# Start-up PSUM layout of the folded weight products and the waits that guard them, in a hand-synchronised graph-attention kernel

A Trainium2 kernel in raw Bass, reviewed for correctness before it was run.

## The reference

~~~python
import numpy as np
import jax
import jax.numpy as jnp
def _softmax(x, axis=-1):
    return jax.nn.softmax(x, axis=axis)
def _gelu(x):
    return jax.nn.gelu(x, approximate=True)
def _silu(x):
    return jax.nn.silu(x)
def _sigmoid(x):
    return jax.nn.sigmoid(x)
def _layernorm(x, axis=-1, eps=1e-05):
    m = jnp.mean(x, axis=axis, keepdims=True)
    v = jnp.var(x, axis=axis, keepdims=True)
    return (x - m) / jnp.sqrt(v + eps)
def _scatter_add(tgt, idx, src, axis=0):
    return tgt.at[idx].add(src)
def _segment_sum(src, seg, n):
    return jax.ops.segment_sum(src, seg, n)
kernel_name = 'mk_adj_resnorm_d1_adj_r2_4f5836'
def setup_inputs(seed: int=0):
    np.random.seed(seed)
    _w = jnp.asarray
    def _rec_inputs():
        import jax
        import jax.numpy as jnp
        _gk = jax.random.key(seed)
        x = -0.0005207 + 1.001 * jax.random.normal(jax.random.fold_in(_gk, 1), (4096, 128), jnp.float32)
        _a = jax.random.bernoulli(jax.random.fold_in(_gk, 2), 0.000976562, (4096, 4096))
        _a = jnp.logical_or(_a, jnp.swapaxes(_a, -1, -2))
        _a = jnp.logical_or(_a, jnp.eye(4096, dtype=bool))
        adj = _a.astype(jnp.int32)
        return (x, adj)
    x, adj = _rec_inputs()
    def _L0_gnn_setup():
        import math
        import jax, jax.numpy as jnp
        import numpy as np
        N = 4096
        F_IN = 128
        F_OUT = 128
        key = jax.random.key(seed)
        ks = jax.random.split(key, 9)
        s = 1.0 / math.sqrt(F_IN)
        return {'x': jax.random.normal(ks[0], (N, F_IN), dtype=jnp.float32), 'adj': jax.random.randint(ks[1], (N, N), 0, 2, dtype=jnp.int32), 'Wq': jax.random.uniform(ks[2], (F_OUT, F_IN), jnp.float32, -s, s), 'bq': jax.random.uniform(ks[3], (F_OUT,), jnp.float32, -s, s), 'Wk': jax.random.uniform(ks[4], (F_OUT, F_IN), jnp.float32, -s, s), 'bk': jax.random.uniform(ks[5], (F_OUT,), jnp.float32, -s, s), 'Wv': jax.random.uniform(ks[6], (F_OUT, F_IN), jnp.float32, -s, s), 'bv': jax.random.uniform(ks[7], (F_OUT,), jnp.float32, -s, s)}
    _L0_gnn_all = _L0_gnn_setup()
    _L0_gnn_in = {k: v for k, v in _L0_gnn_all.items() if k in ('Wq', 'bq', 'Wk', 'bk', 'Wv', 'bv')}
    del _L0_gnn_all
    return {'x': x, 'adj': adj, 'L0_gnn_Wq': _L0_gnn_in['Wq'], 'L0_gnn_bq': _L0_gnn_in['bq'], 'L0_gnn_Wk': _L0_gnn_in['Wk'], 'L0_gnn_bk': _L0_gnn_in['bk'], 'L0_gnn_Wv': _L0_gnn_in['Wv'], 'L0_gnn_bv': _L0_gnn_in['bv']}
def reference(x, adj, L0_gnn_Wq, L0_gnn_bq, L0_gnn_Wk, L0_gnn_bk, L0_gnn_Wv, L0_gnn_bv):
    import jax
    import jax.numpy as jnp
    def _L0_gnn_ref(x, adj, Wq, bq, Wk, bk, Wv, bv):
        import math
        import jax, jax.numpy as jnp
        import numpy as np
        N = 4096
        F_IN = 128
        F_OUT = 128
        q = x @ Wq.T + bq
        k = x @ Wk.T + bk
        v = x @ Wv.T + bv
        d = q.shape[-1]
        scores = q @ k.T / jnp.sqrt(jnp.asarray(d, q.dtype))
        neg = jnp.asarray(-9000000000000000.0, scores.dtype)
        scores = jnp.where(adj > 0, scores, neg)
        attention = jax.nn.softmax(scores, axis=-1)
        att = attention @ v
        return jax.nn.elu(att)
    x = _layernorm(x + _L0_gnn_ref(x, adj, L0_gnn_Wq, L0_gnn_bq, L0_gnn_Wk, L0_gnn_bk, L0_gnn_Wv, L0_gnn_bv), axis=-1)
    return x
_drawn_inputs = setup_inputs
def setup_inputs(seed=0):
    import zlib
    import numpy as np
    out = dict(_drawn_inputs(seed))
    spreads = {}
    factors = {'L0_gnn_bq': 8.0, 'L0_gnn_bk': 8.0}
    for name, (base, spread) in spreads.items():
        noise = np.random.default_rng([zlib.crc32(name.encode()), seed]).standard_normal(out[name].shape)
        drawn = base * np.exp(spread * noise) if base else spread * noise
        out[name] = jnp.asarray(drawn.astype(out[name].dtype))
    for name, factor in factors.items():
        out[name] = (out[name] * factor).astype(out[name].dtype)
    return out
~~~

## The kernel before

This version failed with a data race:

~~~text
PsumBankConflict: PSUM bank conflict (core 0): PE WRITE(ps_scores1) and the earlier DVE READ(ps_scores1) both use PSUM bank 2, partitions 0-31, and nothing orders them: the earlier instruction is DVE instruction #3 and engine PE is only synchronized with DVE instructions through #2. Two engines may not access one 2048-byte PSUM bank within the same 32-partition quadrant at the same time, reads included and whether or not their bytes overlap (here partitions 0-127 on DVE and 0-127 on PE): the bank is one single-ported RAM per partition and the hardware does not arbitrate. On trn2 the NEFF runs to completion and NRT reports TRAINIUM_NC_ERROR_TYPE_PSUM_COLLISION (NRT_EXEC_COMPLETED_WITH_ERR, code 1004), a colliding read can return corrupted data and a colliding Activation or DVE write is mostly dropped; measured for every pairing of a PE write, an Activation read or write and a DVE read or write in one block, clean across quadrants and across banks. Order the two with a semaphore wait, or put them on different banks. (neuron-cc's scheduler fences such pairs, in a pass concourse does not run; Tile serializes the accesses to each PSUM bank.)
Prior Instruction I-982 : DVE TensorCopy out=[dt.float32@bq_k_set:[[1, 128], [1, 1]]] in=[dt.float32@ps_scores1_set+128:[[1024, 128], [1, 1]]]  update:S[fold_copied]++1
[cut]
~~~

Parts that the change does not touch are left out, as marked.

~~~python
import math
from contextlib import ExitStack
import concourse.bass as bass
from concourse import mybir
ALU = mybir.AluOpType
ACT = mybir.ActivationFunctionType
AX_X = mybir.AxisListType.X
F32 = mybir.dt.float32
F16 = mybir.dt.float16
I32 = mybir.dt.int32
P = 128
STEPS = 8
BANK = 512
PIECE = 2 * BANK
MASKED = -9000000000000000.0
EPS = 1e-5
LOG_P_SCALE = 15.0 * math.log(2.0)
DMA_COLS = (PIECE, PIECE)
BY_DMA = len(DMA_COLS)
FIRST_PE = sum(DMA_COLS) // BANK
PE_GROUPS = STEPS - FIRST_PE
T_AT = {4: 6, 5: 7, 6: 8, 7: 10}
PV_ORDER = (4, 5, 6, 0, 1, 7, 2, 3)
Q_AT = (4, 6, 8, 10, 11, 12, 13)
V_AT = (3, 3, 3, 4, 5, 6, 7, 8)
X_BY_DVE = (1, 2, 3)
X_FIRST = 6
X_AT = {6: 3, 7: 3}
POOL_OPS = 11
LOW_PARTS = 4
LAST_OPS = 9
WARM_UP = 12
X_CHUNKS = ((0, 1), (1, 2), (2, 3), (3, 4), (4, 6), (6, 8))
HAS_ATT, HAS_Y, HAS_MEAN = 2, 5, 6
def attention_kernel(nc, x, adj, wq, bq, wk, bk, wv, bv, out):
    N, D = x.shape
    TILES = N // P
    PIECES = N // PIECE
    BLOCKS = BANK // P
    SCALE = float(D) ** -0.5
    VW = 2 * D
    assert D == P and N == STEPS * BANK and TILES % 2 == 0
    with ExitStack() as ctx:
        def sb(name, shape, dt):
            return ctx.enter_context(nc.sbuf_tensor(name, shape, dt))
        def psum(name, shape):
            return ctx.enter_context(nc.psum_tensor(name, shape, F32))
        def sem(name):
            return ctx.enter_context(nc.semaphore(name))
        ps_scores = [psum(f"ps_scores{n}", [P, PIECE]) for n in range(2)]
        ps_t = [psum(f"ps_t{n}", [P, BANK]) for n in range(2)]
        ps_out = [psum(f"ps_out{n}", [P, BANK]) for n in range(2)]
        x_rows = sb("x_rows", [P, TILES, D], F32)
        x_t = sb("x_t", [P, N], F32)
# ... lines 55 to 59 left out
        row_w = sb("row_w", [P, D], F32)
        row_b = sb("row_b", [P, 1], F32)
        row_raw = sb("row_raw", [P, TILES], F32)
        row_bias = sb("row_bias", [P, TILES], F32)
        row_prod = sb("row_prod", [P, 2, BLOCKS, D], F32)
        b_cols = sb("b_cols", [P, 2], F32)
        bv_rows = sb("bv_rows", [P, D], F32)
        ident = sb("ident", [P, P], F32)
        q_hi = sb("q_hi", [P, N], F16)
        q_lo = sb("q_lo", [P, N], F16)
        k_hi = sb("k_hi", [P, N], F16)
        k_lo = sb("k_lo", [P, N], F16)
        v_parts = sb("v_parts", [P, TILES, VW], F16)
        v_sb = sb("v_sb", [P, 2, BLOCKS, D], F32)
        adj_sb = [sb(f"adj{n}", [P, N], I32) for n in range(2)]
        mask_sb = [a[:, :].bitcast(F32) for a in adj_sb]
        s_sb = [sb(f"scores{n}", [P, N], F32) for n in range(2)]
        max_parts = sb("max_parts", [P, 2, PIECES], F32)
        neg_max = sb("neg_max", [P, 2], F32)
        p_hi = sb("p_hi", [P, PE_GROUPS, BANK], F16)
        p_lo = sb("p_lo", [P, PE_GROUPS, BANK], F16)
        p_rows = [sb(f"p_rows{c}", [P, 2 * DMA_COLS[c]], F16) for c in range(BY_DMA)]
        p_turned = [[sb(f"p_turned{c}_{n}", [P, 2 * DMA_COLS[c] // P, P], F16) for n in range(2)] for c in range(BY_DMA)]
        max_raw = sb("max_raw", [P, 2], F32)
        max_log = sb("max_log", [P, 2], F32)
        max_full = sb("max_full", [P, 2], F32)
        p_sums = sb("p_sums", [P, 2, PIECES], F32)
        p_sum = sb("p_sum", [P, 2], F32)
        recip = sb("recip", [P, 2], F32)
        att2 = sb("att2", [P, 2, 2 * D], F32)
        att_sum = sb("att_sum", [P, 2, D], F32)
        att = sb("att", [P, 2, D], F32)
        neg = sb("neg", [P, 2, D], F32)
        pos = sb("pos", [P, 2, D], F32)
        exp_neg = sb("exp_neg", [P, 2, D], F32)
        res = sb("res", [P, 2, D], F32)
        y = sb("y", [P, 2, D], F32)
        act_junk = sb("act_junk", [P, D], F32)
        y_sum = sb("y_sum", [P, 2], F32)
        neg_mean = sb("neg_mean", [P, 2], F32)
        sq_sum = sb("sq_sum", [P, 2], F32)
        var = sb("var", [P, 2], F32)
        rstd = sb("rstd", [P, 2], F32)
        stat_consts = sb("stat_consts", [P, 5], F32)
        expm1 = sb("expm1", [P, 2, D], F32)
        var_eps = sb("var_eps", [P, 2], F32)
        centred = sb("centred", [P, 2, D], F32)
        y_out = sb("y_out", [P, 2, D], F32)
        moment_parts = sb("moment_parts", [P, 6], F32)
        moments = sb("moments", [P, 2], F32)
        w_in = sem("w_in")
        wv_in = sem("wv_in")
        b_in = sem("b_in")
        bv_in = sem("bv_in")
        x_in = [sem(f"x_in{n}") for n in range(len(X_CHUNKS))]
        consts_set = sem("consts_set")
        ident_set = sem("ident_set")
        wide_set = sem("wide_set")
        fold_ready = sem("fold_ready")
        fold_copied = sem("fold_copied")
        row_ready = sem("row_ready")
        row_copied = sem("row_copied")
        row_multiplied = sem("row_multiplied")
        row_done = sem("row_done")
        wvt_ready = sem("wvt_ready")
        wvt_copied = sem("wvt_copied")
        xt_ready = sem("xt_ready")
        xt_copied = sem("xt_copied")
        xt_copied_dve = sem("xt_copied_dve")
        k_hi_made = sem("k_hi_made")
        k_lo_made = sem("k_lo_made")
        proj_ready = sem("proj_ready")
        proj_hi = sem("proj_hi")
        proj_lo = sem("proj_lo")
        v_ready = sem("v_ready")
        v_copied = sem("v_copied")
        v_lo = sem("v_lo")
        adj_in = [[sem(f"adj_in{n}_{h}") for h in range(2)] for n in range(2)]
        mask_ready = sem("mask_ready")
        scores_ready = sem("scores_ready")
        masked_ready = sem("masked_ready")
        max_found = sem("max_found")
        log_added = sem("log_added")
        full_found = sem("full_found")
        max_ready = sem("max_ready")
        exp_done = sem("exp_done")
        pt_ready = sem("pt_ready")
        phi_ready = sem("phi_ready")
        plo_ready = sem("plo_ready")
        masking_begun = sem("masking_begun")
        turn_begun = sem("turn_begun")
        rows_hi = sem("rows_hi")
        rows_lo = sem("rows_lo")
        turned = [sem(f"turned{c}") for c in range(BY_DMA)]
        pv_done = sem("pv_done")
        psum_found = sem("psum_found")
        recip_ready = sem("recip_ready")
        att_ready = sem("att_ready")
        relu_ready = sem("relu_ready")
        expneg_ready = sem("expneg_ready")
        ysum_ready = sem("ysum_ready")
        sqsum_ready = sem("sqsum_ready")
        pool_done = sem("pool_done")
        late_done = [sem(f"late_done{n}") for n in range(2)]
        last_pt = sem("last_pt")
        last_hi_dve = sem("last_hi_dve")
        last_hi_act = sem("last_hi_act")
        last_plo = sem("last_plo")
        last_pv = sem("last_pv")
        last_done = sem("last_done")
        last_exp = sem("last_exp")
        last_rstd = sem("last_rstd")
        stored = [sem(f"stored{n}") for n in range(2)]
        x_tiled = x.rearrange("(t p) d -> p t d", p=P)
        adj_tiled = adj.rearrange("(t p) m -> t p m", p=P)
        out_tiled = out.rearrange("(t p) d -> t p d", p=P)
        ps_four = ps_t + ps_out
        def ps_xt(g):
            return ps_four[g if g < 4 else g % 2][:, :]
        ps_fold = ps_scores[1]
        FOLD, FOLD_B, WV, ROW, ROW_B = (slice(a, b) for a, b in ((0, D), (D, D + 1), (2 * D, 3 * D), (BANK, BANK + D),
                                                              (BANK + D, BANK + D + 1)))
        def ps_q(g):
            return ps_scores[0][:, BANK:PIECE] if g == 0 else ps_t[g % 2][:, :]
        by_act = [g for g in range(STEPS) if g not in X_BY_DVE]
        def wait_x_copied(engine, g):
            if g in X_BY_DVE:
                engine.wait_ge(xt_copied_dve, X_BY_DVE.index(g) + 1)
            else:
                engine.wait_ge(xt_copied, by_act.index(g) + 1)
        def wait_x_free(engine, g):
            wait_x_copied(engine, g)
            engine.wait_ge(k_lo_made, g + 1)
        def wait_x_in(engine, g):
            for n, (begin, end) in enumerate(X_CHUNKS):
                if begin <= g < end:
                    engine.wait_ge(x_in[n], 16)
        def q_at(t):
            return [1 + Q_AT.index(t)] if t in Q_AT else []
        def v_at(t):
            return [g for g in range(STEPS) if V_AT[g] == t]
        def ps_v(g):
            return ps_out[g % 2]
        def pv_count(i, g):
            return STEPS * i + PV_ORDER.index(g) + 1
        def exp_count(i, c):
            return PIECES * i + c + 1
        def bank_of(s, g):
            return (PE_GROUPS * s + g - FIRST_PE) % 2
        LAST = TILES - 1
        LAST_PE = DMA_COLS[0] // BANK
        last_ps = [ps_scores[n // 2][:, n % 2 * BANK:(n % 2 + 1) * BANK] for n in range(4)]
        last_ps = dict(zip(range(LAST_PE, STEPS), last_ps + [ps_t[0][:, :], ps_t[1][:, :]]))
        def last_high(g):
            if g >= FIRST_PE:
                return p_hi[:, g - FIRST_PE, :]
            return p_turned[g // 2][1][:, g % 2 * BLOCKS:(g % 2 + 1) * BLOCKS, :].rearrange("p b r -> p (b r)")
        def last_low(g):
            if g >= FIRST_PE:
                return p_lo[:, g - FIRST_PE, :]
            half = DMA_COLS[g // 2] // P + g % 2 * BLOCKS
            return p_turned[g // 2][1][:, half:half + BLOCKS, :].rearrange("p b r -> p (b r)")
        block = ctx.enter_context(nc.Block())
        @block.sync
        def _(sp):
            for n, (begin, end) in enumerate(X_CHUNKS):
                tiles = slice(begin * BLOCKS, end * BLOCKS)
                sp.dma_start(x_rows[:, tiles, :], x_tiled[:, tiles, :]).then_inc(x_in[n], 16)
                if n == 2:
                    sp.dma_start(b_cols[:, 0:1], bq.rearrange("(p a) -> p a", a=1)).then_inc(b_in, 16)
                    sp.dma_start(b_cols[:, 1:2], bk.rearrange("(p a) -> p a", a=1)).then_inc(b_in, 16)
            sp.dma_start(bv_rows[:, :], bv.rearrange("(a d) -> a d", a=1).to_broadcast([P, D])).then_inc(bv_in, 16)
            def load_half(i, slot, h, first):
                if not first:
                    sp.wait_ge(masked_ready, PIECES * (i - 2) + 2 * h + 2)
                cols = slice(2 * h * PIECE, 2 * (h + 1) * PIECE)
                sp.dma_start(adj_sb[slot][:, cols], adj_tiled[i, :, cols]).then_inc(adj_in[slot][h], 16)
            def load(i, slot):
                for h in range(2):
                    load_half(i, slot, h, True)
            def store(i, slot):
                sp.wait_ge(pool_done, POOL_OPS * (i + 1))
                sp.dma_start(out_tiled[i], y_out[:, slot, :]).then_inc(stored[slot], 16)
            def turn(i, s, c):
                sp.wait_ge(rows_lo, BY_DMA * i + c + 1)
                sp.sem_inc(turn_begun, 1)
                sp.dma_start_transpose(p_turned[c][s][:, :, :], p_rows[c][:, :]).then_inc(turned[c], 16)
            def period(p, n, head=True, turns_0=True, turns_1=True, stores=True, loads=True):
                if turns_1:
                    turn(p - 2, n, 1)
                if head:
                    load_half(p + 1, 1 - n, 1, False)
                if stores:
                    store(p - 4, n)
                if turns_0:
                    turn(p - 1, 1 - n, 0)
                if loads:
                    load_half(p + 2, n, 0, False)
            load(0, 0)
            load(1, 1)
            period(0, 0, head=False, turns_0=False, turns_1=False, stores=False)
            period(1, 1, turns_1=False, stores=False)
            period(2, 0, stores=False)
            period(3, 1, stores=False)
            with sp.Fori(2, TILES // 2 - 1) as pair:
                for n in range(2):
                    period(2 * pair + n, n)
            period(TILES - 2, 0, loads=False)
            period(TILES - 1, 1, head=False, loads=False)
            turn(LAST - 1, 0, 1)
            store(LAST - 3, 0)
            turn(LAST, 1, 0)
            for i, slot in ((LAST - 2, 1), (LAST - 1, 0)):
                sp.wait_ge(late_done[slot], POOL_OPS)
                sp.dma_start(out_tiled[i], y_out[:, slot, :]).then_inc(stored[slot], 16)
            sp.wait_ge(last_done, LAST_OPS)
            sp.dma_start(out_tiled[TILES - 1], y_out[:, 1, :]).then_inc(stored[1], 16)
            for n in range(2):
                sp.wait_ge(stored[n], 16 * (TILES // 2))
        @block.gpsimd
        def _(pool):
            nc.gpsimd.memset(ident[:, :], 0.0).then_inc(consts_set, 1)
            for n, value in enumerate((-1.0 / D, 1.0 / D, EPS, -0.5, -1.0)):
                nc.gpsimd.memset(stat_consts[:, n:n + 1], value).then_inc(consts_set, 1)
            pool.wait_ge(consts_set, 6)
            nc.gpsimd.affine_select(out=ident[:, :], in_=ident[:, :], compare_op=ALU.not_equal, fill=1.0,
                                    base=0, pattern=[[-1, P]], channel_multiplier=1).then_inc(ident_set, 1)
            def row_terms(g):
                rows = slice(g * BLOCKS, (g + 1) * BLOCKS)
                pool.wait_ge(row_copied, 2)
                wait_x_in(pool, g)
                if g >= 2:
                    pool.wait_ge(row_done, 2 * g - 2)
                nc.gpsimd.tensor_tensor(row_prod[:, g % 2], x_rows[:, rows, :],
                                        row_w[:, :].rearrange("p (a d) -> p a d", a=1).to_broadcast([P, BLOCKS, D]),
                                        ALU.mult).then_inc(row_multiplied, 1)
            for g in (0, 1):
                row_terms(g)
            for g in range(STEPS):
                rows = slice(g * BLOCKS, (g + 1) * BLOCKS)
                pool.wait_ge(v_copied, 2 * g + 2)
                nc.gpsimd.tensor_tensor(v_parts[:, rows, 0:D], v_sb[:, g % 2], v_parts[:, rows, D:2 * D],
                                        ALU.subtract).then_inc(v_lo, 1)
            def low_rows(i, s, c):
                pool.wait_ge(rows_hi, BY_DMA * i + c + 1)
                w = DMA_COLS[c]
                for b in range(LOW_PARTS):
                    cols = slice(b * w // LOW_PARTS, (b + 1) * w // LOW_PARTS)
                    last = nc.gpsimd.tensor_tensor(p_rows[c][:, w:][:, cols], s_sb[s][:, c * PIECE:c * PIECE + w][:, cols],
                                                   p_rows[c][:, 0:w][:, cols], ALU.subtract)
# ... lines 310 to 323 left out
            def finish_mean(i, s, done, base):
                one = slice(s, s + 1)
                pool.wait_ge(ysum_ready, i + 1)
                nc.gpsimd.tensor_tensor(neg_mean[:, one], y_sum[:, one], stat_consts[:, 0:1], ALU.mult).then_inc(done, 1)
# ... lines 328 to 330 left out
            def finish_norm(i, s, done, base, first):
                one = slice(s, s + 1)
                pool.wait_ge(sqsum_ready, i + 1)
                nc.gpsimd.tensor_tensor(var[:, one], sq_sum[:, one], stat_consts[:, 1:2], ALU.mult).then_inc(done, 1)
# ... lines 335 to 383 left out
        def _(act):
# ... lines 385 to 387 left out
            def copy_x(g):
                act.wait_ge(xt_ready, g + 1)
                nc.scalar.activation(x_t[:, g * BANK:(g + 1) * BANK], ps_xt(g), ACT.Copy).then_inc(xt_copied, 1)
            def high_of_k(g):
                act.wait_ge(xt_ready, g + 1)
                nc.scalar.activation(k_hi[:, g * BANK:(g + 1) * BANK], ps_xt(g), ACT.Copy).then_inc(k_hi_made, 1)
            def high_of_q(g):
                act.wait_ge(proj_ready, g + 1)
                act.wait_ge(fold_copied, 2)
                nc.scalar.activation(q_hi[:, g * BANK:(g + 1) * BANK], ps_q(g), ACT.Identity, bias=bq_k[:, 0:1]).then_inc(proj_hi, 1)
            def copy_v(g):
                act.wait_ge(v_ready, g + 1)
# ... lines 400 to 410 left out
            act.wait_ge(wvt_ready, 1)
            nc.scalar.activation(wv_t[:, :], ps_fold[:, WV], ACT.Copy).then_inc(wvt_copied, 1)
            for g in range(4, STEPS):
                high_of_k(g)
                copy_x(g)
            def exp_piece(i, s, c, first):
                if c == 0:
                    act.wait_ge(max_ready, i + 1)
                    if not first:
                        act.wait_ge(recip_ready, i - 1)
                cols = slice(c * PIECE, (c + 1) * PIECE)
                nc.scalar.activation(s_sb[s][:, cols], s_sb[s][:, cols], ACT.Exp,
                                     bias=neg_max[:, s:s + 1], accum_out=p_sums[:, s, c:c + 1]).then_inc(exp_done, 1)
# ... lines 424 to 512 left out
        def _(dve):
            def low_of_q(g):
                cols = slice(g * BANK, (g + 1) * BANK)
                dve.wait_ge(proj_hi, g + 1)
                nc.vector.scalar_tensor_tensor(out=q_lo[:, cols], in0=ps_q(g), scalar=bq_k[:, 0:1],
                                               in1=q_hi[:, cols], op0=ALU.add, op1=ALU.subtract).then_inc(proj_lo, 1)
            def row_sums(g):
                rows = slice(g * BLOCKS, (g + 1) * BLOCKS)
                dve.wait_ge(row_multiplied, g + 1)
                nc.vector.tensor_reduce(row_raw[:, rows], row_prod[:, g % 2], AX_X, ALU.add).then_inc(row_done, 1)
                dve.wait_ge(row_done, 2 * g + 1)
                nc.vector.tensor_scalar(row_bias[:, rows], row_raw[:, rows], row_b[:, 0:1], None, ALU.add).then_inc(row_done, 1)
            def low_of_k(g):
                cols = slice(g * BANK, (g + 1) * BANK)
                dve.wait_ge(k_hi_made, g + 1)
                nc.vector.tensor_tensor(k_lo[:, cols], ps_xt(g), k_hi[:, cols], ALU.subtract).then_inc(k_lo_made, 1)
            def copy_x(g):
                dve.wait_ge(xt_ready, g + 1)
                nc.vector.tensor_copy(x_t[:, g * BANK:(g + 1) * BANK], ps_xt(g)).then_inc(xt_copied_dve, 1)
            def mask_piece(i, s, c):
                cols = slice(c * PIECE, (c + 1) * PIECE)
                dve.wait_ge(adj_in[s][c // 2], 8 * (i - s) + 16)
                nc.vector.tensor_scalar(mask_sb[s][:, cols], adj_sb[s][:, cols], 0.0, MASKED / SCALE,
                                        ALU.is_le, ALU.mult).then_inc(mask_ready, 1)
            def masked_piece(i, s, c, first):
                cols = slice(c * PIECE, (c + 1) * PIECE)
                if not first:
                    if c < BY_DMA:
# ... lines 541 to 588 left out
            def finish_last(i, s):
                one = slice(s, s + 1)
                dve.wait_ge(late_done[s], POOL_OPS)
                dve.wait_ge(last_pv, STEPS)
# ... lines 593 to 611 left out
                dve.wait_ge(last_done, 7)
                nc.vector.tensor_scalar(var_eps[:, one], moments[:, 1:2], EPS, None, ALU.add).then_inc(last_done, 1)
                dve.wait_ge(last_rstd, 1)
                dve.wait_ge(stored[s], 16 * (i // 2))
                nc.vector.tensor_scalar(y_out[:, s, :], y[:, s, :], moments[:, 0:1], rstd[:, one],
                                        ALU.subtract, ALU.mult).then_inc(last_done, 1)
            def period(p, n, has_scores=True, has_1=True, has_2=True, warm=True, makes_mask=True, rows_at={}):
                for j in range(STEPS):
                    for g in range(FIRST_PE, STEPS):
                        if T_AT[g] + 1 == j + STEPS and has_2:
                            low_part(p - 2, n, g)
                        if T_AT[g] + 1 == j and has_1:
                            low_part(p - 1, 1 - n, g)
                    if j % 2 == 1 and has_scores:
                        masked_piece(p, n, j // 2, not warm and p < 2)
                    if j == 7 and has_scores:
                        row_max(p, n)
                    if j == 1 and has_2:
                        reciprocal(p - 2, n)
                    if has_scores and not warm and p == 0:
                        for c in ((1,), (2, 3), (), ())[j // 2] if j % 2 == 1 else ():
                            mask_piece(0, 0, c)
                        for c in ((), (), (0,), (1, 2))[j // 2] if j % 2 == 1 else ():
                            mask_piece(1, 1, c)
                    elif has_scores:
                        if j == 1:
                            mask_piece(p, n, 3)
                        if j in (3, 5, 7) and makes_mask:
                            mask_piece(p + 1, 1 - n, j // 2 - 1)
                    if j in rows_at:
                        row_sums(rows_at[j])
                    if not warm:
                        for m in q_at(STEPS * p + j):
                            low_of_q(m)
            dve.wait_ge(b_in, 16 * 2)
            nc.vector.tensor_copy(bk_wide[:, :], b_cols[:, 1:2].to_broadcast([P, P])).then_inc(wide_set, 1)
            dve.wait_ge(fold_ready, 1)
            nc.vector.tensor_copy(w_qk[:, :], ps_fold[:, FOLD]).then_inc(fold_copied, 1)
            nc.vector.tensor_copy(bq_k[:, 0:1], ps_fold[:, FOLD_B]).then_inc(fold_copied, 1)
            low_of_k(0)
            low_of_k(1)
            low_of_q(0)
            copy_x(1)
            low_of_k(2)
            copy_x(2)
            low_of_k(3)
            dve.wait_ge(row_ready, 1)
            nc.vector.tensor_scalar(row_w[:, :], ps_fold[:, ROW], SCALE, None, ALU.mult).then_inc(row_copied, 1)
            nc.vector.tensor_scalar(row_b[:, 0:1], ps_fold[:, ROW_B], SCALE, None, ALU.mult).then_inc(row_copied, 1)
            copy_x(3)
            for g in range(4, STEPS):
                low_of_k(g)
            mask_piece(0, 0, 0)
            period(0, 0, has_1=False, has_2=False, warm=False, rows_at={5: 0})
            period(1, 1, has_2=False, warm=False, rows_at={4: 1})
            for p in range(2, 6):
                period(p, p % 2, rows_at={2: {2: 2, 6: 3}, 3: {2: 4, 6: 5}, 4: {2: 6, 6: 7}}.get(p, {}))
            with dve.Fori(3, TILES // 2 - 1) as pair:
                for n in range(2):
                    period(2 * pair + n, n)
            period(TILES - 2, 0)
            period(TILES - 1, 1, makes_mask=False)
            low_part(LAST - 1, 0, 5)
            reciprocal(LAST - 1, 0)
            for g in (6, 7):
                late_high_part(g)
                low_part(LAST - 1, 0, g)
            for g in range(LAST_PE, FIRST_PE):
                last_high_part(g)
                last_low_part(g)
            reciprocal(LAST, 1)
            for g in range(FIRST_PE, STEPS):
                last_low_part(g)
            finish_last(LAST, 1)
        @block.tensor
        def _(pe):
            def project_q(g):
                if g == 0:
                    pe.wait_ge(fold_copied, 1)
                elif g < 3:
                    wait_x_free(pe, 6 + g % 2)
                else:
                    pe.wait_ge(proj_lo, g - 1)
                wait_x_copied(pe, g)
                nc.tensor.matmul(ps_q(g), w_qk[:, :], x_t[:, g * BANK:(g + 1) * BANK],
                                 start=True, stop=True).then_inc(proj_ready, 1)
            def project_v(g):
                if g < 2:
                    wait_x_free(pe, 2 + g)
                    pe.wait_ge(wvt_copied, 1)
                else:
                    pe.wait_ge(v_copied, 2 * g - 2)
                wait_x_copied(pe, g)
                for b in range(BLOCKS):
                    t = g * BLOCKS + b
                    last = nc.tensor.matmul(ps_v(g)[:, b * D:(b + 1) * D], x_t[:, t * P:(t + 1) * P], wv_t[:, :],
                                            start=True, stop=True)
                last.then_inc(v_ready, 1)
            def transpose_x(g):
                wait_x_in(pe, g)
                if g >= 4:
                    wait_x_free(pe, g % 2 if g < 6 else g - 2)
                for b in range(BLOCKS):
                    last = nc.tensor.transpose(ps_xt(g)[:, b * P:(b + 1) * P], x_rows[:, g * BLOCKS + b, :], ident[:, :])
                last.then_inc(xt_ready, 1)
            pe.wait_ge(ident_set, 1)
            for n in range(WARM_UP):
                nc.tensor.transpose(ps_t[1][:, n % BLOCKS * P:(n % BLOCKS + 1) * P], ident[:, :], ident[:, :])
            transpose_x(0)
            pe.wait_ge(w_in, 16 * 2)
            nc.tensor.matmul(ps_fold[:, FOLD], w_rows[:, 0, :], w_rows[:, 1, :], start=True, stop=True)
            pe.wait_ge(b_in, 16 * 2)
            nc.tensor.matmul(ps_fold[:, FOLD_B], w_rows[:, 1, :], b_cols[:, 0:1], start=True, stop=True).then_inc(fold_ready, 1)
            transpose_x(1)
            project_q(0)
            transpose_x(2)
            pe.wait_ge(wv_in, 16)
            nc.tensor.transpose(ps_fold[:, WV], w_rows[:, 2, :], ident[:, :]).then_inc(wvt_ready, 1)
            transpose_x(3)
            pe.wait_ge(wide_set, 1)
            nc.tensor.matmul(ps_fold[:, ROW], bk_wide[:, :], w_rows[:, 0, :], start=True, stop=True)
            nc.tensor.matmul(ps_fold[:, ROW_B], bk_wide[:, :], b_cols[:, 0:1], start=True, stop=True).then_inc(row_ready, 1)
            for g in range(4, X_FIRST):
                transpose_x(g)
            def scores(i, j, first):
                c = j // 2
                place = ps_scores[c % 2][:, j % 2 * BANK:(j % 2 + 1) * BANK]
                cols = slice(j * BANK, (j + 1) * BANK)
                rows = bass.ds(i * P, P)
                if j % 2 == 0 and not (first and c < 2):
                    pe.wait_ge(masked_ready, PIECES * i + c - 1)
                if first:
                    pe.wait_ge(k_lo_made, j + 1)
                    if j == 0:
                        pe.wait_ge(proj_lo, 1)
                    if j == 2:
                        pe.wait_ge(wvt_copied, 1)
                        pe.wait_ge(fold_copied, 2)
                        pe.wait_ge(row_copied, 2)
                nc.tensor.matmul(place, q_hi[:, rows], k_hi[:, cols], start=True, stop=False)
                nc.tensor.matmul(place, q_hi[:, rows], k_lo[:, cols], start=False, stop=False)
                last = nc.tensor.matmul(place, q_lo[:, rows], k_hi[:, cols], start=False, stop=True)
                if j % 2 == 1:
                    last.then_inc(scores_ready, 1)
            def transposes(i, s, g, first):
                k = g - FIRST_PE
                bank = bank_of(s, g)
                pe.wait_ge(exp_done, exp_count(i, g // 2))
                if first and k < 2:
                    pe.wait_ge(proj_lo, STEPS - (bank + 1) % 2)
                else:
                    pe.wait_ge(plo_ready, PE_GROUPS * i + k - 1)
                for b in range(BLOCKS):
                    kb = g * BLOCKS + b
                    last = nc.tensor.transpose(ps_t[bank][:, b * P:(b + 1) * P], s_sb[s][:, kb * P:(kb + 1) * P], ident[:, :])
                last.then_inc(pt_ready, 1)
            def values(i, s, g, first):
                if g >= FIRST_PE:
                    pe.wait_ge(plo_ready, PE_GROUPS * i + g - FIRST_PE + 1)
                elif g % 2 == 0 or pv_count(0, g - 1) > pv_count(0, g):
                    pe.wait_ge(turned[g // 2], 16 * i + 16)
                if g == PV_ORDER[0] and not first:
                    pe.wait_ge(att_ready, i - 1)
                if first:
                    pe.wait_ge(v_copied, 2 * STEPS)
                    pe.wait_ge(v_lo, STEPS)
                for b in range(BLOCKS):
                    k = g * BLOCKS + b
                    if g >= FIRST_PE:
                        high = p_hi[:, g - FIRST_PE, b * P:(b + 1) * P]
                        low = p_lo[:, g - FIRST_PE, b * P:(b + 1) * P]
                    else:
                        high = p_turned[g // 2][s][:, g % 2 * BLOCKS + b, :]
                        low = p_turned[g // 2][s][:, DMA_COLS[g // 2] // P + g % 2 * BLOCKS + b, :]
                    nc.tensor.matmul(ps_out[s][:, 0:2 * D], high, v_parts[:, k, :],
                                     start=(g == PV_ORDER[0] and b == 0), stop=False)
                    last = nc.tensor.matmul(ps_out[s][:, D:2 * D], low, v_parts[:, k, D:2 * D],
                                            start=False, stop=(g == PV_ORDER[-1] and b == BLOCKS - 1))
                last.then_inc(pv_done, 1)
            def last_transposes(g):
                pe.wait_ge(exp_done, exp_count(LAST, g // 2))
                if g > 5:
                    pe.wait_ge(plo_ready, PE_GROUPS * (LAST - 1) + g - FIRST_PE + 1)
                for b in range(BLOCKS):
                    kb = g * BLOCKS + b
                    last = nc.tensor.transpose(last_ps[g][:, b * P:(b + 1) * P], s_sb[1][:, kb * P:(kb + 1) * P], ident[:, :])
                last.then_inc(last_pt, 1)
            def last_values(g):
                if g >= LAST_PE:
                    pe.wait_ge(last_plo, g - LAST_PE + 1)
                else:
                    pe.wait_ge(turned[0], 16 * TILES)
                if g == LAST_PE:
                    pe.wait_ge(att_ready, LAST - 1)
                for b in range(BLOCKS):
                    k = g * BLOCKS + b
                    rows = slice(b * P, (b + 1) * P)
                    nc.tensor.matmul(ps_out[1][:, 0:2 * D], last_high(g)[:, rows], v_parts[:, k, :],
                                     start=(g == LAST_PE and b == 0), stop=False)
                    last = nc.tensor.matmul(ps_out[1][:, D:2 * D], last_low(g)[:, rows], v_parts[:, k, D:2 * D],
                                            start=False, stop=(k == TILES - 1))
                last.then_inc(last_pv, 1)
            def period(p, n, has_scores=True, has_1=True, has_2=True, warm=True, first=False):
                for j in range(STEPS):
                    if has_scores:
                        scores(p, j, not warm and p == 0)
                    if not warm:
                        for g in v_at(STEPS * p + j):
                            project_v(g)
                        if p == 0:
                            for g in range(X_FIRST, STEPS):
                                if X_AT[g] == j:
                                    transpose_x(g)
                        for m in q_at(STEPS * p + j):
                            project_q(m)
                    for g in range(FIRST_PE, STEPS):
                        if T_AT[g] == j + STEPS and has_2:
                            transposes(p - 2, n, g, False)
                        if T_AT[g] == j and has_1:
                            transposes(p - 1, 1 - n, g, not warm)
                    if has_2:
                        values(p - 2, n, PV_ORDER[j], first)
            period(0, 0, has_1=False, has_2=False, warm=False)
            period(1, 1, has_2=False, warm=False)
            pe.wait_ge(proj_lo, STEPS)
            pe.wait_ge(v_lo, STEPS)
            period(2, 0, first=True)
            period(3, 1)
            with pe.Fori(2, TILES // 2) as pair:
                for n in range(2):
                    period(2 * pair + n, n)
            transposes(LAST - 1, 0, 6, False)
            values(LAST - 1, 0, 4, False)
            values(LAST - 1, 0, 0, False)
            values(LAST - 1, 0, 1, False)
            transposes(LAST - 1, 0, 7, False)
            values(LAST - 1, 0, 5, False)
            values(LAST - 1, 0, 6, False)
            last_transposes(2)
            last_transposes(3)
            for g in (7, 2, 3):
# ... lines 853 to 857 left out
_INS = ["x", "adj", "L0_gnn_Wq", "L0_gnn_bq", "L0_gnn_Wk", "L0_gnn_bk", "L0_gnn_Wv", "L0_gnn_bv"]
def kernel(**inputs):
# ... lines 860 to 864 left out
    for name in _INS:
        a = _np.ascontiguousarray(inputs[name])
        arrays[f"in_{name}_dram"] = a
        args.append(nc.dram_tensor(f"in_{name}_dram", a.shape, mybir.dt.from_np(a.dtype), kind="ExternalInput").ap())
    out = nc.dram_tensor("out_0_dram", inputs["x"].shape, F32, kind="ExternalOutput").ap()
# ... lines 870 to 873 left out
~~~

## The change

The start-up phase borrows `ps_scores[1]` for the folded query-key weight, its bias column, the transposed value weight and the row-bias weights. The change puts the four products that VectorE reads into the first bank of that tensor and the transposed value weight that ScalarE reads into the second. TensorE now also waits for both fold copies before it writes the row-bias products into the shared first bank. This moves the reported TensorE write off the bank of the fold copies, orders the row-bias writes behind those copies and keeps the two reading engines on separate banks.

~~~diff
--- before.py
+++ after.py
@@ -176,10 +176,10 @@
         ps_four = ps_t + ps_out
         def ps_xt(g):
             return ps_four[g if g < 4 else g % 2][:, :]
         ps_fold = ps_scores[1]
-        FOLD, FOLD_B, WV, ROW, ROW_B = (slice(a, b) for a, b in ((0, D), (D, D + 1), (2 * D, 3 * D), (BANK, BANK + D),
-                                                              (BANK + D, BANK + D + 1)))
+        FOLD, FOLD_B, WV, ROW, ROW_B = (slice(a, b) for a, b in ((0, D), (D, D + 1), (BANK, BANK + D), (2 * D, 3 * D),
+                                                              (3 * D, 3 * D + 1)))
         def ps_q(g):
             return ps_scores[0][:, BANK:PIECE] if g == 0 else ps_t[g % 2][:, :]
         by_act = [g for g in range(STEPS) if g not in X_BY_DVE]
         def wait_x_copied(engine, g):
@@ -728,8 +728,9 @@
             pe.wait_ge(wv_in, 16)
             nc.tensor.transpose(ps_fold[:, WV], w_rows[:, 2, :], ident[:, :]).then_inc(wvt_ready, 1)
             transpose_x(3)
             pe.wait_ge(wide_set, 1)
+            pe.wait_ge(fold_copied, 2)
             nc.tensor.matmul(ps_fold[:, ROW], bk_wide[:, :], w_rows[:, 0, :], start=True, stop=True)
             nc.tensor.matmul(ps_fold[:, ROW_B], bk_wide[:, :], b_cols[:, 0:1], start=True, stop=True).then_inc(row_ready, 1)
             for g in range(4, X_FIRST):
                 transpose_x(g)
~~~

## The check

The check is the build for the chip, then a run in the instruction-level simulator with its race detector on. The run must end, and the outputs must be finite and agree with the reference within bounds. The ways it can end:

A. it passes
B. a data race: two accesses to the same memory (SBUF, PSUM or DRAM) that nothing orders, a PSUM bank conflict among them
C. a semaphore race: a wait that different increments can meet, or an increment or clear that is not ordered with a wait and can change what the wait sees
D. deadlock or hang: instructions wait on each other for ever, whether the build finds the cycle, the simulator stops, or the run times out
E. NaN or inf turns up in an output or on the way
F. wrong values: finite, but they differ from the reference by more than the check allows
G. a read of memory that was never written or still holds another tile's data, or an access out of bounds
H. the build refuses the kernel: no space, an operand or instruction that the hardware rules do not allow, or a check of the builder such as low-precision accumulation
I. the chip stops the program with an error

## The review, before the run

**Banks.** `ps_scores` takes two banks per tensor: 0-1 and 2-3. `ps_t` takes 4 and 5, and `ps_out` takes 6 and 7. After the change FOLD (0-127), FOLD_B (128), ROW (256-383) and ROW_B (384) lie in bank 2. WV (512-639) lies in bank 3.

**The reported pair.** The WV transpose now writes bank 3, which the fold copies never touch. ROW and ROW_B go into bank 2 after `pe.wait_ge(fold_copied, 2)`, so both VectorE reads are finished. VectorE makes both copies right after `fold_ready` and needs nothing later from TensorE, so the new wait cannot block. ScalarE reads only bank 3 and VectorE only bank 2. The first score writes there wait at `j == 2` for `wvt_copied`, `fold_copied` 2 and `row_copied` 2. This area is safe.

**Written bits.** Each start-up product is one matmul with `start=True`. Clearing bits leaves finished data in place, and the slices are disjoint. Safe.

**Other start-up reuse, safe:**
- `transpose_x(4)` and `transpose_x(5)` wait through `wait_x_free` for both the x copy and `k_lo_made`.
- `scores(0, 1)` overwrites `ps_q(0)` in bank 1 after `proj_lo` 1.
- `bq_k`, `w_qk`, `row_w` and `row_b` have direct or transitive waits.

**Least trusted: `ps_xt(g)` for g = 4 to 7.** ScalarE runs `high_of_k(g)` and then `copy_x(g)`. Both read the same `ps_t` bank. VectorE's `low_of_k(g)` reads that bank too, and waits only for `k_hi_made >= g + 1`, which `high_of_k(g)` posts.

For g = 4, `k_hi_made` reaches 5 before `copy_x(4)` runs. VectorE is then ordered only through `high_of_k(4)`. ScalarE's `copy_x(4)` waits only for `xt_ready >= 5`, a TensorE count that says nothing about `low_of_k(4)`. A ScalarE read and a VectorE read of bank 4, partitions 0-127, are left unordered.

The earlier tool message says "reads included", and lists an Activation read with a DVE read among the measured pairings. The Trainium skill's page "PSUM — Partial Sum Buffer" likewise counts ScalarE-read against VectorE-read on one bank and quadrant as a collision. The old run stopped at TensorE's write against VectorE instruction #3, before this place. Blocks 1 to 3 avoid the problem, because VectorE makes both later reads there after ScalarE's only one. Block 0 depends on an order that is not shown.

**A second fault behind it.** At `j == 3` of period 0 TensorE issues `project_v` 0, 1 and 2, and only then `transpose_x(6)`. `project_v(2)` waits for `v_copied >= 2`, which is ScalarE's `copy_v(0)`.

`copy_v(0)` needs `v_ready` 1, hence `wvt_copied`. On ScalarE that increment is followed directly by the loop over g = 4 to 7, so `copy_v(0)` can only come after the loop. At g = 6 the loop waits for `xt_ready >= 7`, while only blocks 0 to 5 have been transposed, giving 6. TensorE waits for ScalarE and ScalarE for TensorE. VectorE is stuck as well, at `low_of_k(6)`.

The blocks 4 and 5 reads execute before this stall. The earlier failure was raised mid-run by ordering rather than by a timed overlap, so the bank conflict should be reported first. If the detector ignored read-read pairs, the hang would surface instead.

**Steady state.** The visible score, transpose and value reuse waits (`masked_ready`, `plo_ready`, `att_ready`) match their trip counts. The hidden parts were not checked. Shapes, dtypes and numerics are unchanged by the diff, and no build problem shows, since the same instructions were built before.

**Chances:** A 4%, B 70%, C 2%, D 20%, E 1%, F 1%, G 1%, H 1%, I 0%.

Forecast: B

## The result

The version failed with a data race.

~~~text
PsumBankConflict: PSUM bank conflict (core 0): DVE READ(ps_t0) and the earlier Activation READ(ps_t0) both use PSUM bank 4, partitions 0-31, and nothing orders them: the earlier instruction is Activation instruction #12 and engine DVE is only synchronized with Activation instructions through #11. Two engines may not access one 2048-byte PSUM bank within the same 32-partition quadrant at the same time, reads included and whether or not their bytes overlap (here partitions 0-127 on Activation and 0-127 on DVE): the bank is one single-ported RAM per partition and the hardware does not arbitrate. On trn2 the NEFF runs to completion and NRT reports TRAINIUM_NC_ERROR_TYPE_PSUM_COLLISION (NRT_EXEC_COMPLETED_WITH_ERR, code 1004), a colliding read can return corrupted data and a colliding Activation or DVE write is mostly dropped; measured for every pairing of a PE write, an Activation read or write and a DVE read or write in one block, clean across quadrants and across banks. Order the two with a semaphore wait, or put them on different banks. (neuron-cc's scheduler fences such pairs, in a pass concourse does not run; Tile serializes the accesses to each PSUM bank.)
Prior Instruction I-632 : ACT Activation wait:S[xt_ready]>=5 out=[dt.float32@x_t_set+2048:[[4096, 128], [1, 512]]] in=[dt.float32@ps_t0_set:[[512, 128], [1, 512]], 0, 1, 0] func=ActivationFunctionType.Copy  update:S[xt_copied]++1
Current Instruction I-1003 : DVE TensorTensor wait:S[k_hi_made]>=5 out=[dt.float16@k_lo_set+2048:[[4096, 128], [1, 512]]] in=[dt.float32@ps_t0_set:[[512, 128], [1, 512]], dt.float16@k_hi_set+2048:[[4096, 128], [1, 512]]] op=AluOpType.subtract  update:S[k_lo_made]++1
~~~

## The repair

A later version passed the same check. Against the failing version:

~~~diff
--- before.py
+++ after.py
@@ -16,22 +16,22 @@
 EPS = 1e-5
 LOG_P_SCALE = 15.0 * math.log(2.0)
 DMA_COLS = (PIECE, PIECE)
 BY_DMA = len(DMA_COLS)
 FIRST_PE = sum(DMA_COLS) // BANK
 PE_GROUPS = STEPS - FIRST_PE
 T_AT = {4: 6, 5: 7, 6: 8, 7: 10}
 PV_ORDER = (4, 5, 6, 0, 1, 7, 2, 3)
 Q_AT = (4, 6, 8, 10, 11, 12, 13)
-V_AT = (3, 3, 3, 4, 5, 6, 7, 8)
+V_FIRST = 2
+V_AT = {2: 3, 3: 4, 4: 5, 5: 6, 6: 7, 7: 8}
 X_BY_DVE = (1, 2, 3)
 X_FIRST = 6
-X_AT = {6: 3, 7: 3}
 POOL_OPS = 11
 LOW_PARTS = 4
 LAST_OPS = 9
 WARM_UP = 12
 X_CHUNKS = ((0, 1), (1, 2), (2, 3), (3, 4), (4, 6), (6, 8))
 HAS_ATT, HAS_Y, HAS_MEAN = 2, 5, 6
 def attention_kernel(nc, x, adj, wq, bq, wk, bk, wv, bv, out):
     N, D = x.shape
     TILES = N // P
@@ -191,19 +191,19 @@
             wait_x_copied(engine, g)
             engine.wait_ge(k_lo_made, g + 1)
         def wait_x_in(engine, g):
             for n, (begin, end) in enumerate(X_CHUNKS):
                 if begin <= g < end:
                     engine.wait_ge(x_in[n], 16)
         def q_at(t):
             return [1 + Q_AT.index(t)] if t in Q_AT else []
         def v_at(t):
-            return [g for g in range(STEPS) if V_AT[g] == t]
+            return [g for g in V_AT if V_AT[g] == t]
         def ps_v(g):
             return ps_out[g % 2]
         def pv_count(i, g):
             return STEPS * i + PV_ORDER.index(g) + 1
         def exp_count(i, c):
             return PIECES * i + c + 1
         def bank_of(s, g):
             return (PE_GROUPS * s + g - FIRST_PE) % 2
         LAST = TILES - 1
@@ -405,20 +405,22 @@
             copy_x(0)
             high_of_k(0)
             high_of_k(1)
             high_of_q(0)
             high_of_k(2)
             high_of_k(3)
             act.wait_ge(wvt_ready, 1)
             nc.scalar.activation(wv_t[:, :], ps_fold[:, WV], ACT.Copy).then_inc(wvt_copied, 1)
             for g in range(4, STEPS):
+                if g >= X_FIRST:
+                    copy_v(g - X_FIRST)
+                copy_x(g)
                 high_of_k(g)
-                copy_x(g)
             def exp_piece(i, s, c, first):
                 if c == 0:
                     act.wait_ge(max_ready, i + 1)
                     if not first:
                         act.wait_ge(recip_ready, i - 1)
                 cols = slice(c * PIECE, (c + 1) * PIECE)
                 nc.scalar.activation(s_sb[s][:, cols], s_sb[s][:, cols], ACT.Exp,
                                      bias=neg_max[:, s:s + 1], accum_out=p_sums[:, s, c:c + 1]).then_inc(exp_done, 1)
             def high_part(i, s, g, first):
@@ -622,18 +624,20 @@
                             low_part(p - 2, n, g)
                         if T_AT[g] + 1 == j and has_1:
                             low_part(p - 1, 1 - n, g)
                     if j % 2 == 1 and has_scores:
                         masked_piece(p, n, j // 2, not warm and p < 2)
                     if j == 7 and has_scores:
                         row_max(p, n)
                     if j == 1 and has_2:
                         reciprocal(p - 2, n)
+                    if has_scores and not warm and p == 0 and j in (1, 3):
+                        low_of_k(X_FIRST + j // 2)
                     if has_scores and not warm and p == 0:
                         for c in ((1,), (2, 3), (), ())[j // 2] if j % 2 == 1 else ():
                             mask_piece(0, 0, c)
                         for c in ((), (), (0,), (1, 2))[j // 2] if j % 2 == 1 else ():
                             mask_piece(1, 1, c)
                     elif has_scores:
                         if j == 1:
                             mask_piece(p, n, 3)
                         if j in (3, 5, 7) and makes_mask:
@@ -653,19 +657,19 @@
             low_of_q(0)
             copy_x(1)
             low_of_k(2)
             copy_x(2)
             low_of_k(3)
             dve.wait_ge(row_ready, 1)
             nc.vector.tensor_scalar(row_w[:, :], ps_fold[:, ROW], SCALE, None, ALU.mult).then_inc(row_copied, 1)
             nc.vector.tensor_scalar(row_b[:, 0:1], ps_fold[:, ROW_B], SCALE, None, ALU.mult).then_inc(row_copied, 1)
             copy_x(3)
-            for g in range(4, STEPS):
+            for g in range(4, X_FIRST):
                 low_of_k(g)
             mask_piece(0, 0, 0)
             period(0, 0, has_1=False, has_2=False, warm=False, rows_at={5: 0})
             period(1, 1, has_2=False, warm=False, rows_at={4: 1})
             for p in range(2, 6):
                 period(p, p % 2, rows_at={2: {2: 2, 6: 3}, 3: {2: 4, 6: 5}, 4: {2: 6, 6: 7}}.get(p, {}))
             with dve.Fori(3, TILES // 2 - 1) as pair:
                 for n in range(2):
                     period(2 * pair + n, n)
@@ -811,24 +815,24 @@
                                      start=(g == LAST_PE and b == 0), stop=False)
                     last = nc.tensor.matmul(ps_out[1][:, D:2 * D], last_low(g)[:, rows], v_parts[:, k, D:2 * D],
                                             start=False, stop=(k == TILES - 1))
                 last.then_inc(last_pv, 1)
             def period(p, n, has_scores=True, has_1=True, has_2=True, warm=True, first=False):
                 for j in range(STEPS):
                     if has_scores:
                         scores(p, j, not warm and p == 0)
                     if not warm:
+                        if p == 0 and j == 3:
+                            for g in range(V_FIRST):
+                                project_v(g)
+                                transpose_x(X_FIRST + g)
                         for g in v_at(STEPS * p + j):
                             project_v(g)
-                        if p == 0:
-                            for g in range(X_FIRST, STEPS):
-                                if X_AT[g] == j:
-                                    transpose_x(g)
                         for m in q_at(STEPS * p + j):
                             project_q(m)
                     for g in range(FIRST_PE, STEPS):
                         if T_AT[g] == j + STEPS and has_2:
                             transposes(p - 2, n, g, False)
                         if T_AT[g] == j and has_1:
                             transposes(p - 1, 1 - n, g, not warm)
                     if has_2:
                         values(p - 2, n, PV_ORDER[j], first)
~~~

## Which parts matter

Each of these was run through the same check:

- only the part of the repair at lines 200 to 200 (from `return [g for g in range(STEPS) if V_AT[g] == t]`) of the failing version: was refused by the build ("IndexError: tuple index out of range /   line 383, in attention_kernel: @block.scalar /   line 485, in _: period(0, 0, has_1=False, has_2=False, has_3=False, warm=False)")
- only the part of the repair at lines 414 to 415 (from `high_of_k(g)`) of the failing version: failed with a data race ("RaceCondition: Single-core race (core 0) / WRITE(v_sb) without proper synchronization with prior op READ(v_sb) which is Pool instruction #15, but this WRITE is only synchronized with Pool instructions through #12. / Prior Instruction I-252 :  PL TensorTensor wait:S[v_copied]>=2 out=[dt.float16@v_parts_set:[[8192, 128], [256, 4], [1, 128]]] in=[dt.float32@v_sb_set:[[1024, 128], [1, 512]], dt.float16@v_parts_set+128:[[8192, 128], [256, 4], [1, 128]]] op=AluOpType.subtract  update:S[v_lo]++1")
- the repair without its part at lines 631 to 631 (from `if has_scores and not warm and p == 0:`) of the failing version: deadlocked ("DeadlockException: Deadlock detected! / simulate(): machine quiescent with 18 timeline(s) still parked — deadlock: /   core 0 I-1023: parked on SemWait { wait: SyncWait { sync_type: semaphore, id: 127, ant_name: Some("proj_hi"), wait_mode: sem_ge_imm, wait_value: Some(2), wait_reg: None }, receive_overhead_ns: 7 }")
- the repair without its part at lines 662 to 662 (from `for g in range(4, STEPS):`) of the failing version: failed with a data race ("PsumBankConflict: PSUM bank conflict (core 0): DVE READ(ps_t1) and the earlier PE WRITE(ps_t1) both use PSUM bank 5, partitions 0-31, and nothing orders them: the earlier instruction is PE instruction #82 and engine DVE is only synchronized with PE instructions through #70. Two engines may not access one 2048-byte PSUM bank within the same 32-partition quadrant at the same time, reads included and whether or not their bytes overlap (here partitions 0-127 on PE and 0-127 on DVE): the bank is one single-ported RAM per partition and the hardware does not ar")
- only the part of the repair at lines 631 to 631 (from `if has_scores and not warm and p == 0:`) of the failing version: failed with a data race, as before
- only the part of the repair at lines 662 to 662 (from `for g in range(4, STEPS):`) of the failing version: failed with a data race, as before

## Why

**The fault.** In the failing version ScalarE runs, for g = 4 to 7, `high_of_k(g)` and then `copy_x(g)`. Both read the same bank through `ps_xt(g)`, and for g = 4 that is `ps_t0`, bank 4. `copy_x(g)` waits only for `xt_ready`. VectorE's `low_of_k(g)` reads the same bank after `dve.wait_ge(k_hi_made, g + 1)`.

`high_of_k(0)` to `high_of_k(3)` bring `k_hi_made` to 4, and `high_of_k(4)` brings it to 5. VectorE's wait for 5 therefore covers `high_of_k(4)` and nothing after it. `copy_x(4)` is the next ScalarE instruction, and neither that copy nor `low_of_k(4)` waits for the other.

The tool shows this pair. The prior instruction waits `xt_ready>=5` and writes `x_t_set+2048`, which is g = 4 since 4 × 512 = 2048. The current one waits `k_hi_made>=5` and writes `k_lo_set+2048`. VectorE is synchronized "through #11", and the copy is #12.

The change does not touch these lines, so the fault was in the code before it. The reported change did its own work. Up to its stop the run shows no conflict on `ps_scores1`, and the repair leaves the new bank layout and the `fold_copied` wait alone.

**What removes it.** The repair puts `copy_x(g)` before `high_of_k(g)`. The instruction that posts `k_hi_made` is then ScalarE's last read of the bank, so the same wait covers both reads. This is a real order. The repair's context shows block 0 already written that way: `copy_x(0)`, then `high_of_k(0)`.

The runs agree. The part at lines 414 to 415, which holds this swap and the early `copy_v` calls, gets past this bank conflict. The parts at 631 and at 662, each alone, fail as before.

**The other lines.** The part at 414 to 415 alone then races on `v_sb`, against Pool's read for g = 0 (`v_copied>=2`). The likely reason is that the old `V_AT` still holds 0 and 1, so `copy_v` runs twice for them. The ScalarE period is left out. However, changing line 200 alone makes the build fail inside it, so it does call `v_at`. That build failure is plain: the values of the old tuple reach 8, and `V_AT[8]` does not exist.

Lines 631 and 662 belong together, because they move `low_of_k(6)` and `low_of_k(7)` into period 0.
- **Without 631** nobody issues them. In code order TensorE reaches `project_q(1)`, which waits for `k_lo_made >= 8`, while the count stops at 6. VectorE reaches `low_of_q(1)`, which waits for `proj_hi` 2. That is the parked wait printed.
- **Without 662** they run twice. `k_lo_made` then releases TensorE to write `ps_t1` before the second read. This is inferred from the code; the writing instruction is not printed.

**Not settled.** The swap alone was not run. By code order it would meet a hang. At j = 3 TensorE issues `project_v(0)`, `project_v(1)`, `project_v(2)`, and only then `transpose_x(6)`. `project_v(2)` waits for `v_copied` 2, from `copy_v(0)`. ScalarE must first pass `copy_x(6)`, which waits for `xt_ready` 7, and that comes from `transpose_x(6)`. The repair breaks this cycle by interleaving the two on TensorE and placing `copy_v` in ScalarE's loop. Whether the swap and the TensorE reorder would be enough, without the early `copy_v` and the 631 and 662 parts, was not run.

## On a chip

Yes, whenever the two reads overlap in time: the Trainium skill's page "PSUM — Partial Sum Buffer" reports that a ScalarE read and a VectorE read of one bank and quadrant raise the collision error and mostly return wrong data. Both reads can start once `high_of_k(4)` has finished, so overlap is possible here, and wrong data could then enter `x_t` and `k_lo`. How often the two would overlap in this kernel on a chip is shown by nothing above.

## The review in hindsight

The review named the right letter, the right pair and the right block. The deciding step was asking what `k_hi_made >= 5` proves: "VectorE is then ordered only through `high_of_k(4)`". It then found no count connecting `copy_x(4)` with `low_of_k(4)`. It also used the earlier message's "reads included" and did not dismiss two reads as harmless.

Blocks 1 to 3 served as a good contrast, since there VectorE makes both later reads. Block 0 was rightly left open; the repair's context now shows the copy before `high_of_k(0)`, which is the safe order.

The hang behind the race was argued from code order. The repair changes those lines among others, but no run isolates the hang, so it stays unproved.

One small flaw: the review kept open "If the detector ignored read-read pairs", although the printed message already said "reads included".

## What to carry to other kernels

When one engine reads a PSUM bank twice and another engine's wait is met by the first read, that wait does not order the second read; check which read posts the semaphore, and whether another read of the bank follows it. Count two unordered reads by different engines as a conflict on one bank and quadrant. After a fix for one reported conflict, check every other place where two engines share a bank, on other banks too, because the run stopped at the first. When a call moves from one place to another, remove it at the old place in the same change: here the half-moves deadlocked or raced.
